# A change to a kernel

A Trainium2 kernel in raw Bass. Each change is traced through the code before it is run; then its result is given, and at the end why.

## The inputs

From the reference program:

~~~python
kernel_name = 'mk_macaron_d1_jaxref_r8_d34b66'
~~~

The reference program's inputs, by name, type and shape:

~~~text
L0_attn_hidden_states: float32 [1, 2048, 512]
L0_attn_Wq: float32 [4096, 512]
L0_attn_Wk: float32 [1024, 512]
L0_attn_Wv: float32 [1024, 512]
L0_attn_Wo: float32 [512, 4096]
L0_attn_Wg: float32 [4096, 512]
L0_attn_Win: float32 [32, 512]
L0_attn_dt_bias: float32 [32]
L0_attn_A_log_bias: float32 [32]
L0_attn_gnorm_w: float32 [128]
L0_ffn_router_weight: float32 [64, 512]
L0_ffn_router_bias: float32 [64]
L0_ffn_expert_bias: float32 [64, 512]
~~~

## The kernel

This version passes the check below. Parts that the changes do not touch are left out, as marked.

~~~python
from collections import namedtuple
from contextlib import ExitStack
import numpy as np
import concourse.bass as bass
from concourse import mybir
F32 = mybir.dt.float32
BF16 = mybir.dt.bfloat16
ALU = mybir.AluOpType
ACT = mybir.ActivationFunctionType
AX = mybir.AxisListType
P = 128
HID = 512
KT = HID // P
# ... lines 14 to 17 left out
BLK = 4
TB = BLK * P
NB = L // TB
NE = 64
TOPK = 8
# ... lines 23 to 28 left out
PK, PQ, PV_, PG, PO = 0, 1, 1 + G, 2 + G, 2 + 2 * G
# ... lines 30 to 61 left out
def build(nc, x, cos, sin, masks, wall, rwt, rb, eb2, wint, dtb, alog, gn, out):
# ... lines 63 to 65 left out
    with ExitStack() as ctx:
        def sb(name, shape, dt=F32):
            return ctx.enter_context(nc.sbuf_tensor(name, shape, dt))
        class Sem:
            def __init__(self, name, per=0, before=0, free=0):
                self.sem = ctx.enter_context(nc.semaphore(name))
                self.per, self.base, self.free = per, before + free, free
            def at(self, g, idx):
                assert self.base + idx >= 0 or (isinstance(g, int) and g * self.per + self.base + idx >= 0), "waits are above zero"
                return g * self.per + (self.base + idx + 1)
        ACC = sb("ACC", [P, NCH, HID])
        def memory(stack, tensors):
            return [stack.enter_context(nc.sbuf_tensor(name, shape, dt)) for name, shape, dt in tensors]
        def expert_memory(stack, e):
            XT, LG, MX, W = memory(stack, ((e + "XT", [P, 2, BLK, HID], F32), (e + "LG", [P, BLK, NE], F32), (e + "MX", [P, BLK, TOPK], F32),
# ... lines 81 to 85 left out
        with ExitStack() as over:
            FINAL = expert_memory(over, "T")
# ... lines 88 to 94 left out
        EG = sb("EG", [P, NCH * H])
        WJ = sb("WJ", [P, NCH * H])
        DT = sb("DT", [P, NCH * H])
        DCH = sb("DCH", [P, NCH * H])
        NG = sb("NG", [P, NCH * H])
# ... lines 100 to 102 left out
        IDB = sb("IDB", [P, P], BF16)
        HALF = sb("HALF", [P, G])
        EPSC = sb("EPSC", [P, G])
        GNH = sb("GNH", [P, 1])
        RWT = sb("RWT", [P, KT, NE])
        RB = sb("RB", [P, NE])
# ... lines 109 to 112 left out
        RSTD = sb("RSTD", [P, 2, 2, BLK])
        NMR = sb("NMR", [P, 2, 2, BLK])
# ... lines 115 to 121 left out
        def logits(f):
            return BANK[7] if f > NB and f % 2 else BANK[0]
        def mix(f, i):
            return BANK[(4, 5)[i % 2] if f < NB else (5, 4, 2, 6)[i] if f == NB else (2, 6, 1, 3)[i] if f == NB + 2 else (5, 4, 1, 3)[i]]
# ... lines 126 to 129 left out
        def acc_at(f, i):
            return f_acc.at(f, i) - 2 * max(0, f - NB - 1)
# ... lines 132 to 152 left out
        SS = sb("SS", [P, G])
# ... lines 154 to 218 left out
        f_mv, f_ve, f_rstd, f_nmr = ([Sem(f"{n}{w}", 1) for w in range(2)] for n in ("f_mv", "f_ve", "f_rstd", "f_nmr"))
        f_bs = [Sem(f"f_bs{w}", 4) for w in range(2)]
        f_xn = Sem("f_xn", 4)
        f_tp, f_xnt, f_lg, f_l, f_mx, f_nm, f_mr, f_mk, f_ex = (Sem(n, k) for n, k in (
            ("f_tp", 4), ("f_xnt", 4), ("f_lg", 1), ("f_l", 1), ("f_mx", 1), ("f_nm", 1), ("f_mr", 1), ("f_mk", 1), ("f_ex", 1)))
        f_rc, f_hrc, f_wu, f_hi, f_lo, f_s8, f_ws = (Sem(n, 1) for n in ("f_rc", "f_hrc", "f_wu", "f_hi", "f_lo", "f_s8", "f_ws"))
        f_rs, f_scl, f_res = Sem("f_rs", 1), Sem("f_scl", 1), Sem("f_res", 4)
        f_wt, f_wtc, f_mix, f_acc = (Sem(n, k) for n, k in (("f_wt", 1), ("f_wtc", 1), ("f_mix", 4), ("f_acc", 4)))
# ... lines 227 to 232 stand in the diff
        d_sent, after_ready = Sem("d_sent"), Sem("after_ready")
        d_series = Sem("d_series", 13)
        a_ready, zero_ready = Sem("a_ready"), Sem("zero_ready")
        x_landed = [Sem(f"x_landed{i}") for i in range(NB)]
        x0_landed = [Sem(f"x0_landed{i}") for i in range(BLK)]
        id_landed, router_landed, c_landed = Sem("id_landed"), Sem("router_landed"), Sem("c_landed")
        rope_landed = Sem("rope_landed")
        out_sent = Sem("out_sent")
# ... lines 241 to 260 left out
        def _(sp):
# ... lines 262 to 266 left out
            sp.dma_start(RWT[:, :, :], rwt).then_inc(router_landed.sem, 16)
            sp.dma_start(RB[:, :], rb).then_inc(router_landed.sem, 16)
# ... lines 269 to 332 left out
            def step(g, n, last):
# ... lines 334 to 351 left out
                if last and n == NCH - 4:
                    sp.wait_ge(ring_full.sem, ring_full.at(g, use_of(NB - 1, NFILL - 1)))
                    sp.dma_start(FINAL.EBF[:, :], eb2).then_inc(bias_landed.sem, 16)
# ... lines 355 to 361 left out
            turn_z(KVH - 1, NCH - 1)
            sp.wait_ge(f_acc.sem, acc_at(NB, BLK - 1))
            sp.dma_start(out[0], ACC[:, 0:BLK, :]).then_inc(out_sent.sem, 16)
            for k in range(1, NB):
                for i in range(BLK):
                    if i in mixed_by_dve(NB + k):
                        sp.wait_ge(f_acc.sem, acc_at(NB + k, i))
                    else:
# ... lines 370 to 375 stand in the diff
            if w == 0 and 0 < f < NB:
                dve.wait_ge(x_landed[f].sem, 16)
            if f >= 2:
                dve.wait_ge(f_nmr[w].sem, f_nmr[w].at(f - 2, 0))
            A = chunks_of(f)
            for i in chunks:
                if w == 0 and f == 0:
                    dve.wait_ge(x0_landed[i].sem, 16)
                if w == 1:
                    dve.wait_ge(f_acc.sem, f_acc.at(f, i))
                if f >= NB:
                    dve.wait_ge(out_free.sem, out_free.at(KVH - 1, (f - NB) * BLK + i))
                nc.vector.bn_stats(BS[:, w, f % 2, i, :], A[:, i, :]).then_inc(f_bs[w].sem, 1)
# ... lines 389 to 394 left out
        def pool_rstd(pool, w, f):
# ... lines 396 to 400 left out
            nc.gpsimd.tensor_tensor(VE[:, w, f % 2, :], MV[:, w, f % 2, :, 1], EPSC[:, :], ALU.add)
            nc.gpsimd.tensor_scalar(NMR[:, w, f % 2, :], MV[:, w, f % 2, :, 0], -1.0, None, ALU.mult).then_inc(f_ve[w].sem, 1)
            pool.wait_ge(f_ve[w].sem, f_ve[w].at(f, 0))
            nc.gpsimd.tensor_tensor(RSTD[:, w, f % 2, :], VE[:, w, f % 2, :], HALF[:, 0:BLK], ALU.pow).then_inc(f_rstd[w].sem, 1)
            pool.wait_ge(f_rstd[w].sem, f_rstd[w].at(f, 0))
            nc.gpsimd.tensor_tensor(NMR[:, w, f % 2, :], NMR[:, w, f % 2, :], RSTD[:, w, f % 2, :], ALU.mult).then_inc(f_nmr[w].sem, 1)
        def t_free(pe, kind, f, i):
# ... lines 408 to 411 left out
            if kind == "turn":
                pe.wait_ge(f_xnt.sem, f_xnt.at(f, i))
# ... lines 414 to 417 left out
        def pe_centre(pe):
            pe.wait_ge(router_landed.sem, 32)
            for k in range(KT):
                ins = nc.tensor.matmul(BANK[5][:, 0:NE], ONES, RWT[:, k, :], start=(k == 0), stop=(k == KT - 1))
            ins.then_inc(r_sums.sem, 1)
        def dve_centre(dve):
            dve.wait_ge(r_sums.sem, 1)
            nc.vector.scalar_tensor_tensor(RWT[:, :, :], BANK[5][:, None, 0:NE].broadcast_to([P, KT, NE]), -1.0 / HID, RWT[:, :, :],
                                           ALU.mult, ALU.add).then_inc(r_centred.sem, 1)
        def pe_turn(pe, f, chunks=range(BLK)):
            A = chunks_of(f)
            for i in chunks:
# ... lines 430 to 439 left out
                elif f == NB and i:
                    pe.wait_ge(f_xnt.sem, f_xnt.at(NB, (i - 1) // 2))
                elif f == NB + 1 and i < 2:
                    pe.wait_ge(st_ready.sem, st_ready.at(KVH - 1, cs_event(NCH - 2)))
                elif f > NB:
                    pe.wait_ge(f_xnt.sem, f_xnt.at(f, i - 2))
                    if f == NB + 2 and i < 2:
                        pe.wait_ge(f_acc.sem, acc_at(NB, i + 2))
                for k in range(KT):
                    ins = nc.tensor.transpose(turned(f, i)[:, k * P:(k + 1) * P], A[:, i, k * P:(k + 1) * P], IDF[:, :])
                ins.then_inc(f_tp.sem, 1)
        def act_turned(act, f, chunks=range(BLK)):
            for i in chunks:
# ... lines 453 to 457 left out
                nc.scalar.activation(expert(f).XT[:, f % 2, i, :], turned(f, i)[:, :], ACT.Copy).then_inc(f_xnt.sem, 1)
        def pe_logits(pe, f, chunks=range(BLK)):
            if f == 0:
                pe.wait_ge(r_centred.sem, 1)
            elif f < NB:
                pe.wait_ge(f_wtc.sem, f_wtc.at(f - 1, 0))
            elif f == NB:
                pe.wait_ge(f_xnt.sem, f_xnt.at(NB, BLK - 1))
            elif f == NB + 1:
                pe.wait_ge(out_free.sem, out_free.at(KVH - 1, NCH - BLK - 1))
            else:
                pe.wait_ge(f_wtc.sem, f_wtc.at(f - 2, 0))
            for i in chunks:
                pe.wait_ge(f_xnt.sem, f_xnt.at(f, i))
                for k in range(KT):
                    ins = nc.tensor.matmul(logits(f)[:, i * NE:(i + 1) * NE], expert(f).XT[:, f % 2, i, k * P:(k + 1) * P], RWT[:, k, :],
                                           start=(k == 0), stop=(k == KT - 1))
            if BLK - 1 in chunks:
                ins.then_inc(f_lg.sem, 1)
        def dve_logits(dve, f):
            e = expert(f)
            dve.wait_ge(f_lg.sem, f_lg.at(f, 0))
            dve.wait_ge(f_nmr[0].sem, f_nmr[0].at(f, 0))
            for i in range(BLK):
                ins = nc.vector.scalar_tensor_tensor(e.LG[:, i, :], logits(f)[:, i * NE:(i + 1) * NE], RSTD[:, 0, f % 2, i:i + 1], RB[:, :],
                                                     ALU.mult, ALU.add)
            ins.then_inc(f_l.sem, 1)
            dve.wait_ge(f_l.sem, f_l.at(f, 0))
            for i in range(BLK):
                ins = nc.vector.max(e.MX[:, i, :], e.LG[:, i, :])
            ins.then_inc(f_mx.sem, 1)
            dve.wait_ge(f_mx.sem, f_mx.at(f, 0))
            nc.vector.tensor_scalar(e.NM[:, :], e.MX[:, :, 0], -1.0, None, ALU.mult).then_inc(f_nm.sem, 1)
        def dve_choose(dve, f):
            e = expert(f)
            for i in range(BLK):
                ins = nc.vector.match_replace(e.MR[:, i, :], e.MX[:, i, :], e.LG[:, i, :], -3.0e38)
            ins.then_inc(f_mr.sem, 1)
            dve.wait_ge(f_mr.sem, f_mr.at(f, 0))
            nc.vector.tensor_tensor(e.MK[:, :, :], e.LG[:, :, :], e.MR[:, :, :], ALU.not_equal).then_inc(f_mk.sem, 1)
        def dve_weigh(dve, f):
            e = expert(f)
            dve.wait_ge(f_ex.sem, f_ex.at(f, 0))
            dve.wait_ge(f_mk.sem, f_mk.at(f, 0))
            nc.vector.tensor_tensor(e.WU[:, :, :], e.MK[:, :, :], e.EX[:, :, :], ALU.mult).then_inc(f_wu.sem, 1)
            if f:
                dve.wait_ge(f_hrc.sem, f_hrc.at(f - 1, 0))
            nc.vector.reciprocal(e.RC[:, :], e.SUM[:, :]).then_inc(f_rc.sem, 1)
            dve.wait_ge(f_wu.sem, f_wu.at(f, 0))
            if f:
                dve.wait_ge(f_wt.sem, f_wt.at(f - 1, 0))
            nc.vector.tensor_copy(e.WHL[:, :, 0:NE], e.WU[:, :, :]).then_inc(f_hi.sem, 1)
            if f:
                dve.wait_ge(f_ws.sem, f_ws.at(f - 1, 0))
            nc.vector.tensor_reduce(e.S8[:, :], e.WU[:, :, :], AX.X, ALU.add).then_inc(f_s8.sem, 1)
            dve.wait_ge(f_hi.sem, f_hi.at(f, 0))
            nc.vector.tensor_tensor(e.WHL[:, :, NE:2 * NE], e.WU[:, :, :], e.WHL[:, :, 0:NE], ALU.subtract).then_inc(f_lo.sem, 1)
        def act_exp(act, f):
            e = expert(f)
            act.wait_ge(f_nm.sem, f_nm.at(f, 0))
            act.wait_ge(f_l.sem, f_l.at(f, 0))
            for i in range(BLK):
                ins = nc.scalar.activation(e.EX[:, i, :], e.LG[:, i, :], ACT.Exp, bias=e.NM[:, i:i + 1], accum_out=e.SUM[:, i:i + 1])
            ins.then_inc(f_ex.sem, 1)
        def pe_weights(pe, f):
            pe.wait_ge(f_lo.sem, f_lo.at(f, 0))
            if f == 0:
                pe.wait_ge(idb_ready.sem, 1)
            WTP = logits(f)[:, 0:256].bitcast(BF16)
            for i in range(BLK):
                ins = nc.tensor.transpose(WTP[:, i * P:(i + 1) * P], expert(f).WHL[:, i, :], IDB[:, :])
            ins.then_inc(f_wt.sem, 1)
        def act_weights(act, f):
            act.wait_ge(f_wt.sem, f_wt.at(f, 0))
            nc.scalar.activation(expert(f).WT[:, :, :], logits(f)[:, 0:256].bitcast(BF16).rearrange("p (b t) -> p b t", b=BLK),
                                 ACT.Copy).then_inc(f_wtc.sem, 1)
        def pe_mix(pe, f, chunks=range(BLK)):
            pe.wait_ge(f_wtc.sem, f_wtc.at(f, 0))
            if f == 0:
                pe.wait_ge(lows_ready.sem, 2)
            if f == NB:
                pe.wait_ge(lows_ready.sem, 3)
                pe.wait_ge(inter_read.sem, inter_read.at(KVH - 1, in_event(NCH - 1)))
                pe.wait_ge(z_ready.sem, z_ready.at(KVH - 1, NCH - 1))
            for i in chunks:
                if f == NB and i >= 2:
                    pe.wait_ge(f_xnt.sem, f_xnt.at(NB + 1, i))
                elif f == NB + 1 and i >= 2:
                    pe.wait_ge(out_free.sem, out_free.at(KVH - 1, NCH - 4 + i))
                elif f > NB + 1 and i >= 2:
                    pe.wait_ge(f_part.sem, 2 * (f - NB - 2) + i - 1)
                elif f == NB + 2:
                    pe.wait_ge(f_xnt.sem, f_xnt.at(NB + 3, i + 2))
                elif f > NB:
                    pe.wait_ge(f_acc.sem, acc_at(min(f - 1, NB + 1), i))
                elif f < NB and (f or i >= 2):
                    pe.wait_ge(f_acc.sem, f_acc.at(f, i - 2))
                nc.tensor.matmul(mix(f, i)[:, :], expert(f).WT[:, i, :], expert(f).EBH[:, :], start=True, stop=False)
                nc.tensor.matmul(mix(f, i)[:, :], expert(f).WT[:, i, :], expert(f).EBL[:, :], start=False, stop=True).then_inc(f_mix.sem, 1)
        def pool_scales(pool, f):
            e = expert(f)
            pool.wait_ge(f_rc.sem, f_rc.at(f, 0))
            nc.gpsimd.tensor_scalar(e.HRC[:, f % NB, :], e.RC[:, :], 0.5, None, ALU.mult).then_inc(f_hrc.sem, 1)
            pool.wait_ge(f_s8.sem, f_s8.at(f, 0))
            pool.wait_ge(f_hrc.sem, f_hrc.at(f, 0))
            nc.gpsimd.tensor_tensor(e.WS[:, :], e.S8[:, :], e.HRC[:, f % NB, :], ALU.mult).then_inc(f_ws.sem, 1)
            pool.wait_ge(f_ws.sem, f_ws.at(f, 0))
            pool.wait_ge(f_nmr[0].sem, f_nmr[0].at(f, 0))
            if f >= 2:
                pool.wait_ge(f_res.sem, f_res.at(f - 2, 3))
            nc.gpsimd.tensor_tensor(e.BIA[:, f % 2, :], e.WS[:, :], NMR[:, 0, f % 2, :], ALU.mult)
            nc.gpsimd.tensor_tensor(e.RS[:, :], e.WS[:, :], RSTD[:, 0, f % 2, :], ALU.mult).then_inc(f_rs.sem, 1)
            pool.wait_ge(f_rs.sem, f_rs.at(f, 0))
            nc.gpsimd.tensor_scalar(e.SCL[:, f % 2, :], e.RS[:, :], 1.0, None, ALU.add).then_inc(f_scl.sem, 1)
        def pool_residual(pool, f, chunks=range(BLK)):
            e, A = expert(f), chunks_of(f)
            pool.wait_ge(f_scl.sem, f_scl.at(f, 0))
            for i in chunks:
                nc.gpsimd.tensor_scalar(A[:, i, :], A[:, i, :], e.SCL[:, f % 2, i:i + 1], e.BIA[:, f % 2, i:i + 1],
                                        ALU.mult, ALU.add).then_inc(f_res.sem, 1)
        def act_part(act, f, i):
            act.wait_ge(f_hrc.sem, f_hrc.at(f, 0))
            act.wait_ge(f_lg.sem, f_lg.at(NB + 2, 0))
            act.wait_ge(f_mix.sem, f_mix.at(f, i))
            nc.scalar.activation(part(f, i), mix(f, i)[:, :], ACT.Copy, scale=FINAL.HRC[:, f % NB, i:i + 1]).then_inc(f_part.sem, 1)
        def pool_added(pool, f, chunks):
            A = chunks_of(f)
            for i in chunks:
                pool.wait_ge(f_res.sem, f_res.at(f, i))
                pool.wait_ge(f_part.sem, 2 * (f - NB - 1) + i - 1)
                nc.gpsimd.tensor_tensor(A[:, i, :], A[:, i, :], part(f, i), ALU.add).then_inc(f_added.sem, 1)
        def act_residual(act, f, chunks):
            e, A = expert(f), chunks_of(f)
            act.wait_ge(f_scl.sem, f_scl.at(f, 0))
            act.wait_ge(f_res.sem, f_res.at(f - 1, BLK - 1))
            for i in chunks:
                nc.scalar.activation(A[:, i, :], A[:, i, :], ACT.Identity, bias=e.BIA[:, f % 2, i:i + 1],
                                     scale=e.SCL[:, f % 2, i:i + 1]).then_inc(f_res.sem, 1)
        def dve_mixed(dve, f, chunks=None):
            e, A = expert(f), chunks_of(f)
            dve.wait_ge(f_hrc.sem, f_hrc.at(f, 0))
            for i in chunks or mixed_by_dve(f):
                dve.wait_ge(f_res.sem, f_res.at(f, i))
                dve.wait_ge(f_mix.sem, f_mix.at(f, i))
                nc.vector.scalar_tensor_tensor(A[:, i, :], mix(f, i)[:, :], e.HRC[:, f % NB, i:i + 1], A[:, i, :],
                                               ALU.mult, ALU.add).then_inc(f_acc.sem, 1)
        def act_normalise(act, f, chunks=range(BLK)):
            act.wait_ge(f_nmr[1].sem, f_nmr[1].at(f, 0))
            A = chunks_of(f)
            for i in chunks:
                if f:
                    act.wait_ge(f_tp2.sem, f_tp2.at(f - 1, i))
                nc.scalar.activation(XN[:, i, :], A[:, i, :], ACT.Identity, bias=NMR[:, 1, f % 2, i:i + 1],
                                     scale=RSTD[:, 1, f % 2, i:i + 1]).then_inc(f_xn.sem, 1)
# ... lines 612 to 618 left out
        def act_turned2(act, f, chunks=range(BLK)):
            for i in chunks:
                act.wait_ge(f_tp2.sem, f_tp2.at(f, i))
                nc.scalar.activation(XTH[:, :, f * TB + i * P:f * TB + (i + 1) * P],
                                     t_bank("second", f, i)[:, :].rearrange("p (k t) -> p k t", k=KT), ACT.Copy).then_inc(f_xth.sem, 1)
        def dve_turned2(dve, f, chunks=range(BLK)):
            for i in chunks:
                dve.wait_ge(f_xth.sem, f_xth.at(f, i))
                tok = f * TB + i * P
                nc.vector.tensor_tensor(XTL[:, :, tok:tok + P], t_bank("second", f, i)[:, :].rearrange("p (k t) -> p k t", k=KT),
                                        XTH[:, :, tok:tok + P], ALU.subtract).then_inc(f_xtl.sem, 1)
# ... lines 630 to 649 left out
        def dve_dt_in(dve, f):
            dve.wait_ge(d_dot.sem, d_dot.at(f, 0))
            nc.vector.tensor_tensor(rows(block_of(DT, f)), rows(t_bank("dt", f, 0)[:, 0:BH]), by_head(DTB, BLK), ALU.add).then_inc(d_in.sem, 1)
        def dve_dt_abs(dve, q):
            dve.wait_ge(d_in.sem, d_in.at(2 * q + 1, 0))
            nc.vector.scalar_tensor_tensor(pair(EG, q), pair(DT, q), -1.0, pair(DT, q), ALU.mult, ALU.max).then_inc(d_abs.sem, 1)
        def act_dt_exp(act, q):
            act.wait_ge(d_abs.sem, d_abs.at(q, 0))
            nc.scalar.activation(pair(EG, q), pair(EG, q), ACT.Exp, scale=-1.0).then_inc(d_e.sem, 1)
        def dve_series(dve, q, part):
            X, E, R, S, Y = (pair(T, q) for T in (DT, EG, WJ, DCH, NG))
            if part == 0:
                dve.wait_ge(d_e.sem, d_e.at(q, 0))
                nc.vector.tensor_scalar(R, E, 2.0, None, ALU.add).then_inc(d_e2.sem, 1)
                dve.wait_ge(d_e2.sem, d_e2.at(q, 0))
                nc.vector.reciprocal(R, R).then_inc(d_series.sem, 1)
                dve.wait_ge(d_series.sem, d_series.at(q, 0))
                nc.vector.tensor_tensor(S, E, R, ALU.mult).then_inc(d_series.sem, 1)
# ... lines 668 to 684 left out
            nc.vector.scalar_tensor_tensor(rows(Y), rows(X), -1.0, by_head(ALOG), ALU.mult, ALU.mult).then_inc(d_g.sem, 1)
        def sums_bank(f):
            return B_PV if f < 2 else B_OUT
        def pe_sums(pe, f):
            pe.wait_ge(d_g.sem, d_g.at(f // 2, 0))
            if f == 0:
                pe.wait_ge(f_acc.sem, f_acc.at(NB - 1, BLK - 1))
# ... lines 692 to 706 left out
        def act_rows(act, f):
# ... lines 708 to 710 left out
            nc.scalar.activation(NGT, sums_bank(f)[:, 3 * BH:4 * BH], ACT.Copy).then_inc(d_rows.sem, 1)
        def pool_wj(pool, f):
            pool.wait_ge(d_exp.sem, d_exp.at(f, 0))
            nc.gpsimd.tensor_tensor(block_of(WJ, f), block_of(WJ, f), block_of(DT, f), ALU.mult).then_inc(d_wj.sem, 1)
        @block.tensor
        def _(pe):
            def wkt(piece, k):
                return WH[:, piece, k * P:(k + 1) * P], WL[:, piece, k * P:(k + 1) * P]
            def bank_free(g, n, item, use):
                if n is None:
                    if item in EARLY_AFTER:
                        pe.wait_ge(ring_free.sem, ring_free.at(g, EARLY_AFTER[item]))
                    elif item == PG:
                        pe.wait_ge(f_wtc.sem, f_wtc.at(NB - 1, 0))
# ... lines 725 to 913 left out
            def step(g, n, last):
# ... lines 915 to 924 left out
                else:
                    slot("A")
# ... lines 927 to 945 left out
                if n % NCH == 2:
                    fill(g, b + 1, FILLS[3]["A"], n + 1, False, g)
# ... lines 948 to 954 left out
                if last and n == NCH - 2:
                    pe_logits(pe, NB)
# ... lines 957 to 966 left out
            pe_logits(pe, NB + 1, (0, 1))
            pe_weights(pe, NB)
            pe_logits(pe, NB + 1, (2, 3))
            pe_mix(pe, NB)
            project_out(KVH - 1, NCH - 1, True)
            pe_turn(pe, NB + 2)
            pe_weights(pe, NB + 1)
            pe_logits(pe, NB + 2)
# ... lines 975 to 985 stand in the diff
                early = g == 0 and 2 <= i < 6
                if early:
                    act.wait_ge(w_early[i - 2].sem, 16)
                else:
                    act.wait_ge(w_landed[i % 2].sem, g * (NPIECE // 2 * 16) + (i // 2 + 1) * 16 - (32 if g or i >= 6 else 0))
                if i >= PO:
                    act.wait_ge(const_dve.sem, 1)
                nc.scalar.activation(WH[:, i, :], EARLY[i - 2] if early else STAGE[:, i % 2, :], ACT.Copy,
                                     scale=GNH[:, 0:1] if i >= PO else 1.0).then_inc(wh_ready.sem, 1)
# ... lines 995 to 999 left out
            def swap(g, b, j, use):
# ... lines 1001 to 1003 left out
                nc.scalar.activation(QS[0:64, sl, :], bank(g, use)[64:128, :], ACT.Copy)
                nc.scalar.activation(QS[64:128, sl, :], bank(g, use)[0:64, :], ACT.Copy).then_inc(swap_ready.sem, 1)
            def hi(g, b, j):
                act.wait_ge(qf_ready.sem, qf_ready.at(g, 5 * b + j))
                act.wait_ge(inter_full.sem, inter_full.at(g, in_event(4 * (b - 1) - 1)))
                if j:
                    ins = nc.scalar.activation(QH[b % 2][:, j - 1, :], QF[:, j - 1, :], ACT.Copy)
                else:
                    ins = nc.scalar.activation(K2[b % 2][:, 0, :], KF[:, :], ACT.Copy)
                ins.then_inc(qh_ready.sem, 1)
            def values(g, b, use):
# ... lines 1015 to 1017 left out
                nc.scalar.activation(VF[b % 2][:, :], bank(g, use)[:, :], ACT.Copy)
                nc.scalar.activation(VH[b % 2][:, :], bank(g, use)[:, :], ACT.Copy).then_inc(v_ready.sem, 1)
            def gate_slot(b, s):
                return G2[:, s + b % 2 * (s == BLK - 1), :]
            def gate(g, b, s, use):
                act.wait_ge(ring_full.sem, ring_full.at(g, use))
                act.wait_ge(z_ready.sem, z_ready.at(g, 4 * (b - (2 if s == BLK - 1 else 1)) + s))
                nc.scalar.activation(gate_slot(b, s), bank(g, use)[:, :], ACT.Tanh, scale=0.5).then_inc(tanh_ready.sem, 1)
            def decay(g, n):
# ... lines 1027 to 1032 left out
                for h in range(G):
                    c = slice(h * P, (h + 1) * P)
                    ins = nc.scalar.activation(PF[:, c], ROWS[:, n % 2, c], ACT.Exp, bias=tab(NG, g, n)[:, h:h + 1], scale=-1.0)
                ins.then_inc(decay_ready.sem, 1)
            def p_hi(g, n):
                act.wait_ge(p_ready.sem, p_ready.at(g, n))
                act.wait_ge(intra_full.sem, intra_full.at(g, n - 1))
                nc.scalar.activation(PH[:, :], PF[:, :], ACT.Copy).then_inc(ph_ready.sem, 1)
            def wv_hi(g, n):
# ... lines 1042 to 1045 left out
                nc.scalar.activation(WVH[:, :], WVF[:, :, :].rearrange("p h e -> p (h e)"), ACT.Copy).then_inc(wvh_ready.sem, 1)
            def state_hi(g, n):
# ... lines 1048 to 1051 left out
                nc.scalar.activation(STH[:, :], ST[:, :], ACT.Copy).then_inc(sth_ready.sem, 1)
            def square(g, n):
# ... lines 1054 to 1059 left out
                for h in range(G):
                    ins = nc.scalar.activation(YF[:, h * P:(h + 1) * P], B_PV[:, h * P:(h + 1) * P], ACT.Square,
                                               scale=float(P) ** -0.5, accum_out=SS[:, h:h + 1])
                ins.then_inc(ss_ready.sem, 1)
            def z_hi(g, n):
# ... lines 1065 to 1067 left out
                nc.scalar.activation(ZS[:, 0, :], YF[:, :], ACT.Copy).then_inc(zh_ready.sem, 1)
# ... lines 1069 to 1075 left out
            nc.scalar.activation(FIRST.EBH[:, :], FIRST.EBF[:, :], ACT.Copy).then_inc(const_act.sem, 1)
            nc.scalar.activation(WINH[:, :, :], WINF[:, :, :], ACT.Copy).then_inc(const_act.sem, 1)
# ... lines 1078 to 1097 left out
            nc.scalar.activation(ALOG[:, :], ALOG[:, :], ACT.Exp).then_inc(a_ready.sem, 1)
# ... lines 1099 to 1153 left out
            def step(g, n, last):
# ... lines 1155 to 1179 left out
                if now:
                    slot("A")
# ... lines 1182 to 1210 left out
                if s == 0 and now:
                    slot("B")
                    hi(g, b + 1, now["A"])
                if not (last and n >= NCH - 2):
                    decay(g, n + 2)
                if last and n == NCH - 3:
                    act.wait_ge(bias_landed.sem, 16)
                    nc.scalar.activation(FINAL.EBH[:, :], FINAL.EBF[:, :], ACT.Copy).then_inc(const_act.sem, 1)
                if s == 0 and now:
                    slot("C")
                if s == 1 and now:
                    slot("B")
                    hi(g, b + 1, now["A"])
# ... lines 1224 to 1233 left out
            act_exp(act, NB)
            act_turned(act, NB + 1, (2, 3))
            act_weights(act, NB)
            act_exp(act, NB + 1)
            act_turned(act, NB + 2)
            act_weights(act, NB + 1)
            act_turned(act, NB + 3, (0, 1))
            act_exp(act, NB + 2)
            act_turned(act, NB + 3, (2, 3))
# ... lines 1243 to 1253 stand in the diff
                pool.wait_ge(wh_ready.sem, wh_ready.at(g, i))
                nc.gpsimd.tensor_tensor(WL[:, i, :], EARLY[i - 2] if g == 0 and 2 <= i < 6 else STAGE[:, i % 2, :], WH[:, i, :],
                                        ALU.subtract).then_inc(wl_of(i)[0].sem, 1)
            def times_sin(g, b, j):
                sl = (j + 1) % 2
                pool.wait_ge(swap_ready.sem, swap_ready.at(g, 5 * b + j))
                t0 = b % NB * TB
                nc.gpsimd.tensor_tensor(QS[:, sl, :], QS[:, sl, :], SIN[:, t0:t0 + TB], ALU.mult).then_inc(sin_ready.sem, 1)
            def lo(g, b, j):
                pool.wait_ge(qh_ready.sem, qh_ready.at(g, 5 * b + j))
                if j:
                    ins = nc.gpsimd.tensor_tensor(QL[b % 2][:, j - 1, :], QF[:, j - 1, :], QH[b % 2][:, j - 1, :], ALU.subtract)
                else:
                    ins = nc.gpsimd.tensor_tensor(K2[b % 2][:, 1, :], KF[:, :], K2[b % 2][:, 0, :], ALU.subtract)
                ins.then_inc(ql_ready.sem, 1)
            def mask_rows(g, n):
                pool.wait_ge(rows_landed[n % 2].sem, g * (NCH // 2 * 16) + (n // 2 + 1) * 16)
                rows = ROWS[:, n % 2, :].rearrange("p (h i) -> p h i", h=G)
                nc.gpsimd.tensor_tensor(rows, rows, AFTER[:, None, :].broadcast_to([P, G, P]), ALU.add).then_inc(rows_masked.sem, 1)
            def weighted_v(g, n):
# ... lines 1274 to 1280 left out
                nc.gpsimd.tensor_tensor(WVF[:, :, :], VF[b % 2][:, None, s * P:(s + 1) * P].broadcast_to([P, G, P]),
                                            tab(WJ, g, n)[:, :, None].broadcast_to([P, G, P]), ALU.mult).then_inc(wvf_ready.sem, 1)
            def wv_lo(g, n):
# ... lines 1284 to 1287 left out
                nc.gpsimd.tensor_tensor(WVL[:, :], WVF[:, :, :].rearrange("p h e -> p (h e)"), WVH[:, :], ALU.subtract).then_inc(wvl_ready.sem, 1)
            def p_lo(g, n):
                pool.wait_ge(ph_ready.sem, ph_ready.at(g, n))
                nc.gpsimd.tensor_tensor(PL[:, :], PF[:, :], PH[:, :], ALU.subtract).then_inc(pl_ready.sem, 1)
            def z_lo(g, n):
                pool.wait_ge(zh_ready.sem, zh_ready.at(g, n))
                nc.gpsimd.tensor_tensor(ZS[:, 1, :], YF[:, :], ZS[:, 0, :], ALU.subtract).then_inc(zl_ready.sem, 1)
            def inv_rms(g, n):
                pool.wait_ge(ss_ready.sem, ss_ready.at(g, n))
                nc.gpsimd.tensor_tensor(RM[:, :], SS[:, :], EPSC[:, :], ALU.add).then_inc(rm_ready.sem, 1)
# ... lines 1298 to 1313 left out
            nc.gpsimd.tensor_tensor(FIRST.EBL[:, :], FIRST.EBF[:, :], FIRST.EBH[:, :], ALU.subtract).then_inc(lows_ready.sem, 1)
            pool_scales(pool, 0)
            nc.gpsimd.tensor_tensor(WINL[:, :, :], WINF[:, :, :], WINH[:, :, :], ALU.subtract).then_inc(lows_ready.sem, 1)
# ... lines 1317 to 1320 left out
            pool_scales(pool, 1)
# ... lines 1322 to 1328 left out
            pool_scales(pool, 2)
# ... lines 1330 to 1360 left out
            def step(g, n, last):
# ... lines 1362 to 1377 left out
                if s == 1 and now:
                    lo(g, b + 1, FILLS[0]["A"])
                if s == 2 and now:
                    lo(g, b + 1, FILLS[1]["A"])
                    lo(g, b + 1, FILLS[1]["B"])
                if s < 2 and now:
                    sine("A")
# ... lines 1385 to 1406 left out
                if last and n == NCH - 2:
                    pool_rstd(pool, 0, NB + 1)
                    pool.wait_ge(const_act.sem, 3)
                    nc.gpsimd.tensor_tensor(FINAL.EBL[:, :], FINAL.EBF[:, :], FINAL.EBH[:, :], ALU.subtract).then_inc(lows_ready.sem, 1)
# ... lines 1411 to 1415 left out
            for n in steps(True):
                step(KVH - 1, n, True)
            z_lo(KVH - 1, NCH - 1)
            pool_scales(pool, NB)
            pool_residual(pool, NB)
            pool_rstd(pool, 0, NB + 2)
            pool_scales(pool, NB + 1)
            pool_residual(pool, NB + 1)
            pool_rstd(pool, 0, NB + 3)
# ... lines 1425 to 1431 stand in the diff
            def rotated(j):
                return QF[:, j - 1, :] if j else KF[:, :]
            def times_cos(g, b, j, use):
                t0 = b % NB * TB
                dve.wait_ge(swap_ready.sem, swap_ready.at(g, 5 * b + j))
                dve.wait_ge(qh_ready.sem, qh_ready.at(g, 5 * (b - 1) + j))
                if j in (1, 2):
                    dve.wait_ge(ql2_ready.sem, ql2_ready.at(g, 2 * (b - 1) + j - 1))
                else:
                    dve.wait_ge(ql_ready.sem, ql_ready.at(g, 3 * (b - 1) + max(j - 2, 0)))
                nc.vector.tensor_tensor(rotated(j), bank(g, use)[:, :], COS[:, t0:t0 + TB], ALU.mult).then_inc(ring_free.sem, 1)
            def add_sin(g, b, j, use):
                dve.wait_ge(ring_free.sem, ring_free.at(g, use))
                dve.wait_ge(sin_ready.sem, sin_ready.at(g, 5 * b + j))
                nc.vector.tensor_tensor(rotated(j), rotated(j), QS[:, (j + 1) % 2, :], ALU.add).then_inc(qf_ready.sem, 1)
            def q_lo(g, b, j):
                dve.wait_ge(qh_ready.sem, qh_ready.at(g, 5 * b + j))
                nc.vector.tensor_tensor(QL[b % 2][:, j - 1, :], QF[:, j - 1, :], QH[b % 2][:, j - 1, :],
                                        ALU.subtract).then_inc(ql2_ready.sem, 1)
            def v_lo(g, b, use):
                dve.wait_ge(v_ready.sem, v_ready.at(g, b))
                dve.wait_ge(intra_full.sem, intra_full.at(g, 4 * (b - 1) - 1))
                nc.vector.tensor_tensor(VL[b % 2][:, :], bank(g, use)[:, :], VH[b % 2][:, :], ALU.subtract).then_inc(ring_free.sem, 1)
            def silu2(g, b, s, use):
                dve.wait_ge(tanh_ready.sem, tanh_ready.at(g, 4 * b + s))
                slot = G2[:, s + b % 2 * (s == BLK - 1), :]
                nc.vector.scalar_tensor_tensor(slot, slot, 1.0, bank(g, use)[:, :], ALU.add, ALU.mult).then_inc(ring_free.sem, 1)
            def decayed(g, n):
# ... lines 1460 to 1462 left out
                for h in range(G):
                    c = slice(h * P, (h + 1) * P)
                    ins = nc.vector.scalar_tensor_tensor(PF[:, c], B_S[:, c], dt[:, h:h + 1], PF[:, c], ALU.mult, ALU.mult)
                ins.then_inc(p_ready.sem, 1)
            def scale_inter(g, n):
# ... lines 1468 to 1471 left out
                nc.vector.tensor_tensor(YF[:, :].rearrange("p (h e) -> p h e", h=G), B_IN[:, :].rearrange("p (h e) -> p h e", h=G),
                                            tab(EG, g, n)[:, :, None].broadcast_to([P, G, P]), ALU.mult).then_inc(inter_read.sem, 1)
            def combine(g, n):
# ... lines 1475 to 1478 left out
                nc.vector.tensor_tensor(B_PV[:, :], B_PV[:, :], YF[:, :], ALU.add).then_inc(y_ready.sem, 1)
            def update_state(g, n):
# ... lines 1481 to 1489 left out
                for h in range(G):
                    c = slice(h * P, (h + 1) * P)
                    ins = nc.vector.scalar_tensor_tensor(ST[:, c], ST[:, c], dc[:, h:h + 1], B_CS[:, c], ALU.mult, ALU.add)
                ins.then_inc(st_ready.sem, 1)
            def state_lo(g, n):
# ... lines 1495 to 1498 left out
                nc.vector.tensor_tensor(STL[:, :], ST[:, :], STH[:, :], ALU.subtract).then_inc(stl_ready.sem, 1)
            def gated(g, n):
# ... lines 1501 to 1506 left out
                for h in range(G):
                    c = slice(h * P, (h + 1) * P)
                    ins = nc.vector.scalar_tensor_tensor(YF[:, c], B_PV[:, c], RR[:, h:h + 1], G2[:, s + b % 2 * (s == BLK - 1), c],
                                                         ALU.mult, ALU.mult)
# ... lines 1511 to 1518 left out
            def add_out(g, n, last=False):
                dve.wait_ge(out_full.sem, out_full.at(g, n))
                nc.vector.tensor_tensor(ACC[:, n % NCH, :], ACC[:, n % NCH, :], out_bank(n, last)[:, :], ALU.add).then_inc(out_free.sem, 1)
# ... lines 1522 to 1528 left out
            nc.vector.tensor_copy(IDB[:, :], IDF[:, :]).then_inc(idb_ready.sem, 1)
# ... lines 1530 to 1594 left out
            nc.vector.tensor_scalar(AFTER[:, :], TRIF, -FAR, FAR, ALU.mult, ALU.add).then_inc(after_ready.sem, 1)
# ... lines 1596 to 1612 left out
            nc.vector.tensor_scalar(GNH[:, :], GN[:, :], 0.5, None, ALU.mult).then_inc(const_dve.sem, 1)
            silu2(0, 0, 2, 8)
            silu2(0, 0, 3, 9)
            def step(g, n, last):
# ... lines 1617 to 1629 left out
                def add(item):
# ... lines 1631 to 1636 left out
                if s == 1 and now:
                    add(FILLS[0]["C"])
                if s == 2 and now:
                    v_lo(g, b + 1, use(PV_))
                    add(FILLS[1]["B"])
                if s != 2 and n > PEEL:
                    add_out(g, n - 3, last)
                if n == PEEL:
                    slot("A")
# ... lines 1646 to 1651 left out
                if now and n != PEEL:
                    slot("A")
# ... lines 1654 to 1657 left out
                if s < 2 and now:
                    add(now["A"])
# ... lines 1660 to 1664 left out
                if last and n == NCH - 1:
                    dve_stats(dve, 0, NB + 2, (3,))
                    dve_logits(dve, NB)
# ... lines 1668 to 1679 left out
                if s == 0 and now:
                    add(now["B"])
# ... lines 1682 to 1691 left out
            dve_choose(dve, NB)
            dve_weigh(dve, NB)
            add_out(KVH - 1, NCH - 2, True)
            dve_mixed(dve, NB)
            dve_logits(dve, NB + 1)
            dve_choose(dve, NB + 1)
            dve_weigh(dve, NB + 1)
            add_out(KVH - 1, NCH - 1, True)
            dve_stats(dve, 0, NB + 3)
            dve_logits(dve, NB + 2)
# ... lines 1702 to 1712 stand in the diff
    ang = np.arange(L, dtype=f)[None, :] * np.concatenate([inv, inv])[:, None]
    cos, sin = np.cos(ang, dtype=f), np.sin(ang, dtype=f)
    sin[:P // 2] *= f(-1.0)
    t = np.arange(P)
    masks = np.concatenate([(t[:, None] > t[None, :]), (t[:, None] <= t[None, :]), (t[:, None] == t[None, :])], 1).astype(f)
    return cos, sin, masks
def kernel(**inputs):
    import concourse.bacc as bacc
    from concourse.bass_utils import run_bass_kernel_spmd
    a = {k.replace("L0_attn_", "").replace("L0_ffn_", ""): np.asarray(v) for k, v in inputs.items()}
    def by_tile(w):
        return w.reshape(w.shape[0], KT, P).transpose(2, 1, 0)
    cos, sin, masks = constants()
    wall = np.empty((KVH, NPIECE, P, HID), a["Wq"].dtype)
    for g in range(KVH):
        wall[g, PK] = by_tile(a["Wk"][g * P:(g + 1) * P]).reshape(P, HID)
        wall[g, PV_] = by_tile(a["Wv"][g * P:(g + 1) * P]).reshape(P, HID)
        for h in range(G):
            c = slice((g * G + h) * P, (g * G + h + 1) * P)
            wall[g, PQ + h] = by_tile(a["Wq"][c]).reshape(P, HID)
            wall[g, PO + h] = a["Wo"][:, c].T
        wall[g, PG:PG + KT] = by_tile(a["Wg"][g * GW:(g + 1) * GW]).transpose(1, 0, 2)
# ... lines 1735 to 1748 left out
~~~

## The check

Each version is built for the chip and then run in the instruction-level simulator with its race detector on. The run must end, and the outputs must be finite and agree with the reference within bounds. A version can fail by a data race, a semaphore race, a deadlock, NaN or inf, wrong values, a read of memory that it has not written, or a refusal by the build. The simulator fills memory that was never written with NaN and refuses most reads of bytes that still belong to an earlier tile.

## Change 1, to the kernel above

~~~diff
--- before.py
+++ after.py
@@ -227,6 +227,10 @@
         f_tp2, f_xth, f_xtl = (Sem(n, 4) for n in ("f_tp2", "f_xth", "f_xtl"))
         f_part, f_added = Sem("f_part"), Sem("f_added")
         r_sums, r_centred = Sem("r_sums"), Sem("r_centred")
+        h_lg, h_l, h_mx, h_nm, h_mr, h_mk, h_ex, h_wu, h_rc = (Sem(n, 1) for n in (
+            "h_lg", "h_l", "h_mx", "h_nm", "h_mr", "h_mk", "h_ex", "h_wu", "h_rc"))
+        h_hi, h_lo, h_s8, h_hrc, h_ws, h_rs, h_scl, h_wt, h_wtc = (Sem(n, 1) for n in (
+            "h_hi", "h_lo", "h_s8", "h_hrc", "h_ws", "h_rs", "h_scl", "h_wt", "h_wtc"))
         d_dot, d_in, d_cum, d_exp, d_wj, d_turned, d_rows = (Sem(n, 1) for n in (
             "d_dot", "d_in", "d_cum", "d_exp", "d_wj", "d_turned", "d_rows"))
         d_abs, d_e, d_e2, d_g = (Sem(n, 1) for n in ("d_abs", "d_e", "d_e2", "d_g"))
@@ -370,6 +374,107 @@
                         sp.wait_ge(f_added.sem, 2 * (k - 1) + i - 1)
                     sp.dma_start(out[k][:, i, :], ACC[:, k * BLK + i, :]).then_inc(out_sent.sem, 16)
             sp.wait_ge(out_sent.sem, 16 * (1 + (NB - 1) * BLK))
+        END = 2 * NB - 1
+        def half_chunks(h):
+            return (2 * h, 2 * h + 1)
+        def half_slice(h):
+            return slice(2 * h, 2 * h + 2)
+        def pe_half_logits(pe, h):
+            pe.wait_ge(f_wtc.sem, f_wtc.at(END - 2, 0))
+            for i in half_chunks(h):
+                pe.wait_ge(f_xnt.sem, f_xnt.at(END, i))
+                for k in range(KT):
+                    ins = nc.tensor.matmul(logits(END)[:, i * NE:(i + 1) * NE], FINAL.XT[:, END % 2, i, k * P:(k + 1) * P], RWT[:, k, :],
+                                           start=(k == 0), stop=(k == KT - 1))
+            ins.then_inc(h_lg.sem, 1)
+        def dve_half_choose(dve, h):
+            e, S = FINAL, half_slice(h)
+            dve.wait_ge(h_lg.sem, h_lg.at(h, 0))
+            dve.wait_ge(f_nmr[0].sem, f_nmr[0].at(END, 0))
+            for i in half_chunks(h):
+                ins = nc.vector.scalar_tensor_tensor(e.LG[:, i, :], logits(END)[:, i * NE:(i + 1) * NE], RSTD[:, 0, END % 2, i:i + 1], RB[:, :],
+                                                     ALU.mult, ALU.add)
+            ins.then_inc(h_l.sem, 1)
+            dve.wait_ge(h_l.sem, h_l.at(h, 0))
+            for i in half_chunks(h):
+                ins = nc.vector.max(e.MX[:, i, :], e.LG[:, i, :])
+            ins.then_inc(h_mx.sem, 1)
+            dve.wait_ge(h_mx.sem, h_mx.at(h, 0))
+            nc.vector.tensor_scalar(e.NM[:, S], e.MX[:, S, 0], -1.0, None, ALU.mult).then_inc(h_nm.sem, 1)
+            for i in half_chunks(h):
+                ins = nc.vector.match_replace(e.MR[:, i, :], e.MX[:, i, :], e.LG[:, i, :], -3.0e38)
+            ins.then_inc(h_mr.sem, 1)
+            dve.wait_ge(h_mr.sem, h_mr.at(h, 0))
+            nc.vector.tensor_tensor(e.MK[:, S, :], e.LG[:, S, :], e.MR[:, S, :], ALU.not_equal).then_inc(h_mk.sem, 1)
+        def dve_half_weigh(dve, h):
+            e, S = FINAL, half_slice(h)
+            dve.wait_ge(h_ex.sem, h_ex.at(h, 0))
+            dve.wait_ge(h_mk.sem, h_mk.at(h, 0))
+            nc.vector.tensor_tensor(e.WU[:, S, :], e.MK[:, S, :], e.EX[:, S, :], ALU.mult).then_inc(h_wu.sem, 1)
+            dve.wait_ge(f_hrc.sem, f_hrc.at(END - 1, 0))
+            nc.vector.reciprocal(e.RC[:, S], e.SUM[:, S]).then_inc(h_rc.sem, 1)
+            dve.wait_ge(h_wu.sem, h_wu.at(h, 0))
+            dve.wait_ge(f_wt.sem, f_wt.at(END - 1, 0))
+            nc.vector.tensor_copy(e.WHL[:, S, 0:NE], e.WU[:, S, :]).then_inc(h_hi.sem, 1)
+            dve.wait_ge(f_ws.sem, f_ws.at(END - 1, 0))
+            nc.vector.tensor_reduce(e.S8[:, S], e.WU[:, S, :], AX.X, ALU.add).then_inc(h_s8.sem, 1)
+            dve.wait_ge(h_hi.sem, h_hi.at(h, 0))
+            nc.vector.tensor_tensor(e.WHL[:, S, NE:2 * NE], e.WU[:, S, :], e.WHL[:, S, 0:NE], ALU.subtract).then_inc(h_lo.sem, 1)
+        def act_half_exp(act, h):
+            e = FINAL
+            act.wait_ge(h_nm.sem, h_nm.at(h, 0))
+            act.wait_ge(h_l.sem, h_l.at(h, 0))
+            for i in half_chunks(h):
+                ins = nc.scalar.activation(e.EX[:, i, :], e.LG[:, i, :], ACT.Exp, bias=e.NM[:, i:i + 1], accum_out=e.SUM[:, i:i + 1])
+            ins.then_inc(h_ex.sem, 1)
+        def half_turned(h):
+            return logits(END)[:, h * P:(h + 1) * P].bitcast(BF16)
+        def pe_half_weights(pe, h):
+            pe.wait_ge(h_lo.sem, h_lo.at(h, 0))
+            for j, i in enumerate(half_chunks(h)):
+                ins = nc.tensor.transpose(half_turned(h)[:, j * P:(j + 1) * P], FINAL.WHL[:, i, :], IDB[:, :])
+            ins.then_inc(h_wt.sem, 1)
+        def act_half_weights(act, h):
+            act.wait_ge(h_wt.sem, h_wt.at(h, 0))
+            act.wait_ge(f_mix.sem, f_mix.at(END - 1, half_chunks(h)[1]))
+            nc.scalar.activation(FINAL.WT[:, half_slice(h), :], half_turned(h).rearrange("p (b t) -> p b t", b=2), ACT.Copy).then_inc(h_wtc.sem, 1)
+        def pe_half_mix(pe, h):
+            pe.wait_ge(h_wtc.sem, h_wtc.at(h, 0))
+            for i in half_chunks(h):
+                if h:
+                    pe.wait_ge(f_part.sem, 2 * (END - NB - 2) + i - 1)
+                else:
+                    pe.wait_ge(f_acc.sem, acc_at(NB + 1, i))
+                nc.tensor.matmul(mix(END, i)[:, :], FINAL.WT[:, i, :], FINAL.EBH[:, :], start=True, stop=False)
+                nc.tensor.matmul(mix(END, i)[:, :], FINAL.WT[:, i, :], FINAL.EBL[:, :], start=False, stop=True).then_inc(f_mix.sem, 1)
+        def pool_half_scales(pool, h):
+            e, S = FINAL, half_slice(h)
+            pool.wait_ge(h_rc.sem, h_rc.at(h, 0))
+            nc.gpsimd.tensor_scalar(e.HRC[:, END % NB, S], e.RC[:, S], 0.5, None, ALU.mult).then_inc(h_hrc.sem, 1)
+            pool.wait_ge(h_s8.sem, h_s8.at(h, 0))
+            pool.wait_ge(h_hrc.sem, h_hrc.at(h, 0))
+            nc.gpsimd.tensor_tensor(e.WS[:, S], e.S8[:, S], e.HRC[:, END % NB, S], ALU.mult).then_inc(h_ws.sem, 1)
+            pool.wait_ge(h_ws.sem, h_ws.at(h, 0))
+            pool.wait_ge(f_nmr[0].sem, f_nmr[0].at(END, 0))
+            pool.wait_ge(f_res.sem, f_res.at(END - 2, 3))
+            nc.gpsimd.tensor_tensor(e.BIA[:, END % 2, S], e.WS[:, S], NMR[:, 0, END % 2, S], ALU.mult)
+            nc.gpsimd.tensor_tensor(e.RS[:, S], e.WS[:, S], RSTD[:, 0, END % 2, S], ALU.mult).then_inc(h_rs.sem, 1)
+            pool.wait_ge(h_rs.sem, h_rs.at(h, 0))
+            nc.gpsimd.tensor_scalar(e.SCL[:, END % 2, S], e.RS[:, S], 1.0, None, ALU.add).then_inc(h_scl.sem, 1)
+        def act_half_residual(act, i):
+            A = chunks_of(END)
+            act.wait_ge(h_scl.sem, h_scl.at(i // 2, 0))
+            act.wait_ge(f_res.sem, f_res.at(END - 1, BLK - 1))
+            nc.scalar.activation(A[:, i, :], A[:, i, :], ACT.Identity, bias=FINAL.BIA[:, END % 2, i:i + 1],
+                                 scale=FINAL.SCL[:, END % 2, i:i + 1]).then_inc(f_res.sem, 1)
+        def dve_half_mixed(dve, h):
+            A = chunks_of(END)
+            dve.wait_ge(h_hrc.sem, h_hrc.at(h, 0))
+            for i in half_chunks(h):
+                dve.wait_ge(f_res.sem, f_res.at(END, i))
+                dve.wait_ge(f_mix.sem, f_mix.at(END, i))
+                nc.vector.scalar_tensor_tensor(A[:, i, :], mix(END, i)[:, :], FINAL.HRC[:, END % NB, i:i + 1], A[:, i, :],
+                                               ALU.mult, ALU.add).then_inc(f_acc.sem, 1)
         def chunks_of(f):
             return ACC[:, f % NB * BLK:(f % NB + 1) * BLK, :]
         def dve_stats(dve, w, f, chunks=range(BLK)):
@@ -975,11 +1080,13 @@
             pe_turn(pe, NB + 3, (0, 1))
             pe_mix(pe, NB + 1)
             pe_turn(pe, NB + 3, (2, 3))
-            pe_logits(pe, NB + 3)
+            pe_half_logits(pe, 0)
             pe_weights(pe, NB + 2)
+            pe_half_logits(pe, 1)
             pe_mix(pe, NB + 2)
-            pe_weights(pe, NB + 3)
-            pe_mix(pe, NB + 3)
+            for h in range(2):
+                pe_half_weights(pe, h)
+                pe_half_mix(pe, h)
         @block.scalar
         def _(act):
             def split_hi(g, i):
@@ -1243,11 +1350,15 @@
             act_part(act, NB + 1, 2)
             act_part(act, NB + 1, 3)
             act_weights(act, NB + 2)
-            act_exp(act, NB + 3)
+            act_half_exp(act, 0)
             act_part(act, NB + 2, 2)
             act_part(act, NB + 2, 3)
-            act_weights(act, NB + 3)
-            act_residual(act, NB + 3, range(BLK))
+            act_half_weights(act, 0)
+            act_half_exp(act, 1)
+            act_half_residual(act, 0)
+            act_half_weights(act, 1)
+            for i in range(1, BLK):
+                act_half_residual(act, i)
         @block.gpsimd
         def _(pool):
             def split_lo(g, i):
@@ -1425,7 +1536,8 @@
             pool_scales(pool, NB + 2)
             pool_added(pool, NB + 1, (2, 3))
             pool_residual(pool, NB + 2)
-            pool_scales(pool, NB + 3)
+            pool_half_scales(pool, 0)
+            pool_half_scales(pool, 1)
             pool_added(pool, NB + 2, (2, 3))
         @block.vector
         def _(dve):
@@ -1702,11 +1814,13 @@
             dve_choose(dve, NB + 2)
             dve_weigh(dve, NB + 2)
             dve_mixed(dve, NB + 1)
-            dve_logits(dve, NB + 3)
-            dve_choose(dve, NB + 3)
-            dve_weigh(dve, NB + 3)
+            dve_half_choose(dve, 0)
+            dve_half_weigh(dve, 0)
+            dve_half_choose(dve, 1)
+            dve_half_weigh(dve, 1)
             dve_mixed(dve, NB + 2)
-            dve_mixed(dve, NB + 3)
+            dve_half_mixed(dve, 0)
+            dve_half_mixed(dve, 1)
 def constants():
     f = np.float32
     inv = f(1.0) / np.power(f(10000.0), np.arange(0, P, 2, dtype=f) / f(P), dtype=f)
~~~

### Trace

1. The hunks, in diff order.
- Eighteen semaphores `h_lg` … `h_wtc`, each with `per` 1.
- Half-block helpers for `END = 2 * NB - 1`. They touch `logits(END)`, `FINAL` tables, `RSTD`/`NMR`, `ACC`, `mix(END, i)`, and the shared counters `f_mix`, `f_res`, `f_acc`.
- Tensor queue: logits, weights and mix of NB + 3 become two halves, with `pe_half_logits(1)` after `pe_weights(NB + 2)`.
- Scalar queue: exp, weights and residual of NB + 3 are split and interleaved.
- Pool queue: `pool_scales(NB + 3)` becomes two halves.
- Vector queue: logits, choose, weigh and mixed are split.

2. Does END equal NB + 3? The replaced calls use NB + 3 as the last block and `mix` names f up to NB + 3, so 2·NB − 1 = NB + 3 and NB = 4, END = 7. `END % 2` = 1, `END % NB` = 3, as the removed calls had them.

3. Semaphore values. `h_x.at(h, 0)` is h + 1: 1 for half 0 and 2 for half 1. Each helper increments its `h_` semaphore once per half, from one engine, so the counts match. The semaphore total cannot be formed, because many declarations are left out.

4. Do moved waits lose their increments? `f_lg`, `f_l`, `f_hrc`, `f_wtc` and the like stop at f = 6. Printed readers of those at f = 7 were the replaced calls; `act_part` runs with f = 5 and 6 and waits on `f_lg.at(NB + 2, 0)`. `f_mix` still gets four increments for f = 7, in order 0 to 3. `f_res` also gets four: `act_half_residual(0)`, then 1 to 3. `f_acc` gets four from `dve_half_mixed`, fitting `acc_at`, which takes off 2·max(0, 7 − 5) = 4. These close.

5. Deadlock? Vector half 0 needs `h_lg` 1, which needs `f_xnt.at(7, 0)` and `f_xnt.at(7, 1)`, from `act_turned(act, NB + 3, (0, 1))`. `act_half_exp(0)` gives `h_ex` 1, so `dve_half_weigh(0)` gives `h_lo` 1, and PE gives `h_wt` 1. Scalar then copies WT and reaches `act_half_exp(1)`, which needs `h_nm` 2 from the vector queue after its half 0. `act_half_residual(0)` needs `h_scl` 1, which Pool gives from half 0 alone. `act_half_weights(1)` needs `h_lo` 2, which follows `h_ex` 2. `pe_half_mix(0)` waits on `f_acc` of NB + 1, issued by `dve_mixed(NB + 1)` before half 0. For h = 1, `2 * (END - NB - 2) + i - 1` is 3 and 4, the two parts of NB + 2, issued before `act_half_weights(0)`. No cycle appears in the printed order.

6. SBUF reuse. EX and SUM of half 0 are rewritten after `h_nm` 1, which the vector queue issues after its readers of f = 6. RC waits on `f_hrc.at(6, 0)`, WHL on `f_wt.at(6, 0)`, S8 on `f_ws.at(6, 0)`. WT[0:2] waits for `f_mix.at(6, 1)`, WT[2:4] for `f_mix.at(6, 3)`. BIA and SCL slot 1 wait for `f_res.at(5, 3)`. Half 1 uses columns 2 to 3, disjoint from half 0. Every half is written under `FINAL` before it is read. Pool operands are SBUF tables only. No fault here.

7. PSUM layout. f = 7 is odd and above NB, so `logits(END)` is BANK[7] for both halves. Logits use columns 0–127 for h = 0 and 128–255 for h = 1. `half_turned(0)` covers fp32 columns 0–127, `half_turned(1)` 128–255. Bytes of the two halves are disjoint, but the bank and all partitions are the same.

8. Can PE write BANK[7] for half 1 while the vector engine reads half 0? `pe_half_logits(0)` raises `h_lg` to 1 and releases `dve_half_choose(0)`, which reads columns 0–127. PE goes on to `pe_weights(NB + 2)`, which waits on `f_lo.at(6, 0)`; that is raised by `dve_weigh(NB + 2)`, before `dve_mixed(NB + 1)` and the half 0 read. `pe_half_logits(1)` then waits only on `f_wtc.at(5, 0)` and `f_xnt.at(7, 2)`, `f_xnt.at(7, 3)`. Neither stands after the vector read. So a tensor write and a vector read of one bank are unordered.

9. A second place: `pe_half_weights(0)` waits for `h_lo` ≥ 1, raised by the last instruction of `dve_half_weigh(0)`. The vector queue's next instructions are `scalar_tensor_tensor` reads of columns 128–255 in `dve_half_choose(1)`; their waits, `h_lg` ≥ 2 and `f_nmr`, were plausibly met earlier. PE, if through `pe_mix(NB + 2)`, starts two transposes into columns 0–127 at that same moment. Nothing orders the pair. `act_half_weights(0)` also reads this bank soon after `h_wt` 1, unordered with that vector read.

10. Does disjointness by column save it? The Trainium skill's PSUM page says any two of TensorE, ScalarE and VectorE on the same bank and 32-partition quadrant at once raise a collision, disjoint columns included, and that guarding must be by bank and quadrant rather than by address. All 128 partitions are used, so no quadrant separates them. The removed code had no such overlap: `f_lg` rose once after all four chunks, and the weight transposes waited on `f_lo`, after every logit read of that block.

11. Values otherwise: `start=(k == 0)` clears written bits of the bank, not its data, and each accumulation chain finishes before the next starts, so the numbers would survive an ordered run. `bitcast(BF16)` of 128 fp32 columns gives 256 bf16, two tiles of 128, pairs aligned.

12. Weighing: counters, SBUF reuse and deadlock close. The split of BANK[7] between halves leaves PE writes unordered with vector reads in two places, the second with both engines released by one event. The expected first failure is a PSUM bank conflict; the remaining doubt is whether the detector judges by bank or by bytes.

Verdict before the run: it fails with a data race (chance of passing: 23 in 100).

### Result

The version failed with a data race.

~~~text
PsumBankConflict: PSUM bank conflict (core 0): DVE READ(B7) and the earlier PE WRITE(B7) both use PSUM bank 7, partitions 0-31, and nothing orders them: the earlier instruction is PE instruction #10889 and engine DVE is only synchronized with PE instructions through #10877.
Prior Instruction I-14675 :  PE Matmult out=[dt.float32@B7_set+192:[[512, 128], [1, 64]]] in=[dt.float32@RWT_set+192:[[256, 128], [1, 64]], dt.float32@TXT_set+3968:[[4096, 128], [1, 128]]] start_tensor_calc=False stop_tensor_calc=True tile_size=(128, 128) tile_position=(0, 0)  update:S[h_lg]++1
Current Instruction I-28908 : DVE TensorScalarPtr wait:S[f_nmr0]>=8 out=[dt.float32@TLG_set:[[256, 128], [1, 64]]] in=[dt.float32@B7_set:[[512, 128], [1, 64]], dt.float32@RSTD_set+4:[[16, 128], [1, 1]], dt.float32@RB_set:[[64, 128], [1, 64]]] op0=AluOpType.mult reverse0=False op1=AluOpType.add reverse1=False apply_transpose=False is_tensor_scalar_addr=False is_scalar_tensor_tensor=True is_tensor_tensor_scan=False negate_second_output=False 
~~~

## Trying a fix

Step 8 found it: PE #10889 writes chunk 3 into B7, while DVE, ordered only through #10877, reads chunk 0 there. A repair needs separate banks per half, covering step 9 also: BANK[0] for half 1, once `f_wtc` of block 6 shows that bank read.

~~~diff
--- before.py
+++ after.py
@@ -381,9 +381,9 @@
             return slice(2 * h, 2 * h + 2)
         def pe_half_logits(pe, h):
-            pe.wait_ge(f_wtc.sem, f_wtc.at(END - 2, 0))
+            pe.wait_ge(f_wtc.sem, f_wtc.at(END - 2 + h, 0))
             for i in half_chunks(h):
                 pe.wait_ge(f_xnt.sem, f_xnt.at(END, i))
                 for k in range(KT):
-                    ins = nc.tensor.matmul(logits(END)[:, i * NE:(i + 1) * NE], FINAL.XT[:, END % 2, i, k * P:(k + 1) * P], RWT[:, k, :],
+                    ins = nc.tensor.matmul(logits(END - h)[:, i * NE:(i + 1) * NE], FINAL.XT[:, END % 2, i, k * P:(k + 1) * P], RWT[:, k, :],
                                            start=(k == 0), stop=(k == KT - 1))
             ins.then_inc(h_lg.sem, 1)
@@ -393,5 +393,5 @@
             dve.wait_ge(f_nmr[0].sem, f_nmr[0].at(END, 0))
             for i in half_chunks(h):
-                ins = nc.vector.scalar_tensor_tensor(e.LG[:, i, :], logits(END)[:, i * NE:(i + 1) * NE], RSTD[:, 0, END % 2, i:i + 1], RB[:, :],
+                ins = nc.vector.scalar_tensor_tensor(e.LG[:, i, :], logits(END - h)[:, i * NE:(i + 1) * NE], RSTD[:, 0, END % 2, i:i + 1], RB[:, :],
                                                      ALU.mult, ALU.add)
             ins.then_inc(h_l.sem, 1)
@@ -429,5 +429,5 @@
             ins.then_inc(h_ex.sem, 1)
         def half_turned(h):
-            return logits(END)[:, h * P:(h + 1) * P].bitcast(BF16)
+            return logits(END - h)[:, h * P:(h + 1) * P].bitcast(BF16)
         def pe_half_weights(pe, h):
             pe.wait_ge(h_lo.sem, h_lo.at(h, 0))
~~~

Half 0 keeps BANK[7]; half 1 writes, reads and transposes in BANK[0]. Its new wait is for `act_weights(act, NB + 2)`, which stands before `act_half_exp(act, 0)` and needs only `pe_weights(pe, NB + 2)`, already issued, so no cycle follows. Each later transpose still follows its own half's vector reads through `h_lo`. The residual risk is a left-out late use of BANK[0], or an SBUF ordering fault in the new helpers that the bank conflict hid. Chance of passing: 86 in 100.

The patched version passed the check.

The run confirms the cure: each half has its own bank through logits, reads and transposes. It proves no hunk alone; the patched version was not run on a chip. The forecast's "A repair needs separate banks per half" is too strict: with BANK[7] shared, waits that order every access of one half against the other engines' accesses of the other half would also remove the conflict. Half 1's logits give up overlap with Scalar's copy of block 6's weights. The forecast's "needs only `pe_weights(pe, NB + 2)`" is too narrow: `act_weights(act, NB + 2)` also stands behind `act_part(act, NB + 1, 3)`, which waits for the mix of NB + 1.

## Why change 1 failed

The Trainium skill's PSUM page gives the rule: guard by bank × quadrant, not by address. Before the change, one `f_lg` increment after all four chunks kept PE's logit writes ahead of the block's vector reads. A chip can be harmed: where the two accesses overlap in time, that page says a collision is flagged and a colliding read mostly returns wrong data (not run).

The trace in hindsight. The forecast before the run was right. Step 8 decided it, and step 10 supplied the bank rule; both hold. Step 12's doubt, whether the detector judges by bank or by bytes, is settled: it objected at columns 192 to 255 against 0 to 63. Step 9's second place was not reported; the patched version lacks it, because half 1's logits sit in BANK[0] while half 0's transposes stay in BANK[7]. Step 2 is wrong that `mix` names f up to NB + 3: it names only NB and NB + 2, and the later blocks fall to its last branch. Step 3 left the semaphore total open, since it rests on left-out lines, and step 9's "plausibly met earlier" was a guess about timing.

To carry over. When a block's work is split into halves that overlap across engines, check that no two engines touch the same PSUM bank and quadrant, reads included, with nothing ordering them; disjoint columns do not separate TensorE's write of one half from VectorE's read of the other unless a wait orders them.
